# A change to a kernel

A Trainium2 kernel in Tile for eight cores. Each change is traced through the code before it is run; then its result is given, and at the end why.

## The inputs

From the reference program:

~~~python
kernel_name = 'mk_recurrent_d1_jaxref_r8_281d79'
~~~

The reference program's inputs, by name, type and shape, before any split over the cores:

~~~text
L0_attn_x: bfloat16 [16, 256, 128]
L0_attn_Wq: bfloat16 [128, 128]
L0_attn_Aq: bfloat16 [128, 8]
L0_attn_Bq: bfloat16 [8, 128]
L0_attn_Wk: bfloat16 [128, 128]
L0_attn_Ak: bfloat16 [128, 8]
L0_attn_Bk: bfloat16 [8, 128]
L0_attn_Wv: bfloat16 [128, 128]
L0_attn_Av: bfloat16 [128, 8]
L0_attn_Bv: bfloat16 [8, 128]
L0_attn_Wp: bfloat16 [128, 128]
L0_ffn_W1: bfloat16 [8, 128, 512]
L0_ffn_b1: bfloat16 [8, 512]
L0_ffn_W2: bfloat16 [8, 512, 128]
L0_ffn_b2: bfloat16 [8, 128]
L0_ffn_Wr: bfloat16 [128, 8]
L0_ffn_br: bfloat16 [8]
~~~

## The kernel

This version passes the check below.

~~~python
import numpy as np
import ml_dtypes
import concourse.bass as bass
import concourse.tile as tile
from concourse import mybir
from concourse.libnrt import PhysicalAddress, get_dma_mask_from_physical, logical_to_physical_core_id
BF = mybir.dt.bfloat16
F16 = mybir.dt.float16
F32 = mybir.dt.float32
ACTF = mybir.ActivationFunctionType
OP = mybir.AluOpType
AX = mybir.AxisListType
NEG = -1.0e30
MROW = 11
MSC = 64.0
def input_shard_spec():
    return {"L0_attn_x": (("core_a", "core_b", "hbm"), None, None)}
def _bc(ap, axis, n):
    shape = list(ap.shape)
    shape[axis] = n
    return ap.broadcast_to(shape)
def _consts():
    ident = np.eye(128)
    mask = np.where(np.arange(128)[None, :] > np.arange(128)[:, None], NEG, 0.0)
    jt = np.zeros((128, 256))
    for p in range(128):
        if p % 32 in (8, 9, 10):
            jt[p] = np.arange(256)
        if p % 32 == MROW:
            jt[p] = MSC
    start = 2.0 ** (-(2.0 ** (-(4 - 3))))
    slopes = [np.float32(start * start**i) for i in range(16)]
    al = np.zeros((128, 4), np.float32)
    for g in range(4):
        for r in range(4):
            s = np.float32(slopes[4 * g + r])
            for k in range(3):
                part = np.float32(s.astype(ml_dtypes.bfloat16))
                al[32 * r + 8 + k, g] = -part
                s = np.float32(s - part)
    rank = np.tile(8.0 - np.arange(8), (128, 1))
    return (
        np.concatenate([ident, al, rank], axis=1).astype(ml_dtypes.bfloat16),
        np.concatenate([jt, mask, mask.T], axis=1).astype(ml_dtypes.bfloat16),
    )
def kernel(tc, ins, outs):
    nc = tc.nc
    x_d = ins["L0_attn_x"]
    out = outs[0]
    ca_np, cb_np = _consts()
    ca_d = nc.inline_tensor(ca_np, name="ca")
    cb_d = nc.inline_tensor(cb_np, name="cb")
    with (
        tc.sbuf_pool(name="s", bufs=1) as s,
        tc.sbuf_pool(name="w", bufs=2) as w,
        tc.psum_pool(name="pa", bufs=2) as pa,
        tc.psum_pool(name="pf", bufs=2) as pf,
        tc.psum_pool(name="py", bufs=1) as py,
        tc.psum_pool(name="pm", bufs=1) as pm,
    ):
        x = s.tile([128, 2, 2, 128], BF, name="x")
        ca = s.tile([128, 140], BF, name="ca")
        cb = s.tile([128, 512], BF, name="cb")
        la = s.tile([128, 3, 32], BF, name="la")
        lb = s.tile([128, 128], BF, name="lb")
        wqkv = s.tile([128, 3, 128], BF, name="wqkv")
        wp = s.tile([128, 128], BF, name="wp")
        wr = s.tile([128, 8], BF, name="wr")
        br = s.tile([128, 8], BF, name="br")
        b1 = s.tile([8, 512], BF, name="b1")
        b2 = s.tile([8, 128], BF, name="b2")
        w1 = s.tile([128, 8, 512], BF, name="w1")
        w2 = s.tile([128, 8, 4, 128], BF, name="w2")
        nc.vector.memset(la[:], 0.0)
        nc.sync.dma_start(out=x[:], in_=x_d[:, :, :].rearrange("b (p c) d -> p b c d", c=2))
        nc.scalar.dma_start(out=ca[:], in_=ca_d[:, :])
        for i, n in enumerate("qkv"):
            (nc.sync, nc.sync, nc.scalar)[i].dma_start(out=la[:, i, 0:8], in_=ins["L0_attn_A" + n][:, :])
            nc.gpsimd.dma_start(out=lb[32 * i : 32 * i + 8, :], in_=ins["L0_attn_B" + n][:, :])
        for i, n in enumerate("qkv"):
            (nc.scalar, nc.sync, nc.sync)[i].dma_start(out=wqkv[:, i], in_=ins["L0_attn_W" + n][:, :])
        nc.sync.dma_start(out=wr[:], in_=ins["L0_ffn_Wr"][:, :])
        nc.sync.dma_start(out=cb[:], in_=cb_d[:, :])
        nc.gpsimd.dma_start(out=br[:], in_=_bc(ins["L0_ffn_br"][:].unsqueeze(0), 0, 128))
        nc.sync.dma_start(out=b1[:], in_=ins["L0_ffn_b1"][:, :])
        for h in range(2):
            es = slice(4 * h, 4 * h + 4)
            nc.sync.dma_start(out=w1[:, es], in_=ins["L0_ffn_W1"][es].rearrange("e d h -> d e h"))
            nc.sync.dma_start(out=w2[:, es], in_=ins["L0_ffn_W2"][es].rearrange("e (p c) d -> p e c d", c=4))
        nc.sync.dma_start(out=b2[:], in_=ins["L0_ffn_b2"][:, :])
        nc.sync.dma_start(out=wp[:], in_=ins["L0_attn_Wp"][:, :])
        ident = ca[:, 0:128]
        alb = ca[:, 128:132]
        rank = ca[:, 132:140]
        jt = cb[:, 0:256]
        mask2 = _bc(cb[:, 256:384].unsqueeze(1), 1, 2)
        maskT2 = _bc(cb[:, 384:512].unsqueeze(1), 1, 2)
        tiny = s.tile([128, 4], F32, name="tiny")
        mhalf = s.tile([128, 4], F32, name="mhalf")
        wz = s.tile([128, 512], BF, name="wz")
        every = [s.tile([128, 7, 256], BF, name=f"every{b}") for b in range(2)]
        nc.vector.memset(tiny[:], 1.0)
        nc.vector.memset(wz[:], 0.0)
        tiny3 = s.tile([128, 4], F32, name="tiny3")
        nc.scalar.activation(tiny3[:], tiny[:], ACTF.Exp)
        nc.gpsimd.memset(mhalf[:], -0.5)
        psel = s.tile([128, 16, 32], BF, name="psel")
        nc.vector.memset(psel[:], 0.0)
        nc.vector.memset(every[0][:], 0.0)
        nc.vector.memset(every[1][:, 3:7], 0.0)
        nc.gpsimd.memset(every[1][:, 0:3], 0.0)
        ones = s.tile([128, 128], BF, name="ones")
        nc.gpsimd.memset(ones[:], 1.0)
        nc.gpsimd.tensor_copy(psel[:, :, 0:8], ident.rearrange("p (h d) -> p h d", d=8))
        psel = psel[:].rearrange("p h d -> p (h d)")
        pz = py.tile([128, 512], F32, name="pz", tag="y")
        for _ in range(6):
            nc.tensor.matmul(pz[:], wz[:, 0:128], wz[:], start=True, stop=True)
        st = s.tile([128, 4, 6], F32, name="st")
        mv = s.tile([128, 4, 2], F32, name="mv")
        rstd = s.tile([128, 4], F32, name="rstd")
        xn = s.tile([128, 4, 128], F16, name="xn")
        xc = x[:].rearrange("p b c d -> p (b c) d")
        for c in range(4):
            nc.vector.bn_stats(st[:, c], xc[:, c])
        for c in range(4):
            nc.vector.bn_aggr(mv[:, c], st[:, c])
        ve = s.tile([128, 4], F32, name="ve")
        nc.vector.tensor_scalar(ve[:], mv[:, :, 1], 1e-5, None, OP.add)
        nc.gpsimd.tensor_tensor(rstd[:], ve[:], mhalf[:], OP.pow)
        nmr = s.tile([128, 1], F32, name="nmr")
        nc.vector.scalar_tensor_tensor(nmr[:], mv[:, 3:4, 0], -1.0, rstd[:, 3:4], OP.mult, OP.mult)
        nc.scalar.activation(xn[:, 3], xc[:, 3], ACTF.Identity, bias=nmr[:], scale=rstd[:, 3:4])
        for c in range(3):
            nc.vector.tensor_scalar(xn[:, c], xc[:, c], mv[:, c, 0:1], rstd[:, c : c + 1], OP.subtract, OP.mult)
        al = s.tile([128, 4], F32, name="al")
        nc.vector.tensor_copy(al[:], alb)
        aT = s.tile([96, 128], BF, name="aT")
        ps = pf.tile([96, 128], BF, name="paT", tag="f")
        nc.tensor.transpose(ps[:], la[:].rearrange("p n r -> p (n r)"), ident)
        nc.scalar.activation(aT[:], ps[:], ACTF.Copy, scale=2.0)
        xT = s.tile([128, 4, 128], BF, name="xT")
        pt = pf.tile([128, 4, 128], BF, name="pt", tag="f")
        for c in range(4):
            nc.tensor.transpose(pt[:, c], xc[:, c], ident)
        nc.scalar.copy(xT[:], pt[:])
        pab = pa.tile([128, 2, 512], F32, name="pab", tag="a")
        pav = pm.tile([128, 128], F32, name="pav", tag="m")
        for i in range(3):
            dst = pab[:, i, 0:128] if i < 2 else pav[:]
            nc.tensor.matmul(dst, aT[32 * i : 32 * i + 8, :], lb[32 * i : 32 * i + 8, :], start=True, stop=True)
        we = s.tile([128, 3, 128], F16, name="we")
        nc.vector.tensor_tensor(we[:, 0:2], pab[:, :, 0:128], wqkv[:, 0:2], OP.add)
        nc.vector.tensor_tensor(we[:, 2], pav[:], wqkv[:, 2], OP.add)
        xnT = s.tile([128, 2, 256], F16, name="xnT")
        ptn = pm.tile([128, 2, 2, 128], F32, name="ptn", tag="m")
        for c in range(4):
            nc.tensor.matmul(ptn[:, c // 2, c % 2], xn[:, c], ident, start=True, stop=True)
        pw = pa.tile([128, 2, 512], F32, name="pw", tag="a")
        nc.tensor.matmul(pw[:, 0], we[:, 0], psel, start=True, stop=True)
        nc.tensor.matmul(pw[:, 1], we[:, 1], psel, start=True, stop=True)
        pwv = pf.tile([128, 128], F32, name="pwv", tag="f")
        nc.tensor.matmul(pwv[:], we[:, 2], ident, start=True, stop=True)
        wqT = s.tile([128, 512], F16, name="wqT")
        wkT = s.tile([128, 512], F16, name="wkT")
        wvT = s.tile([128, 128], F16, name="wvT")
        nc.scalar.activation(wqT[:], pw[:, 0], ACTF.Copy, scale=1.0 / np.sqrt(8.0))
        nc.scalar.copy(wkT[:], pw[:, 1])
        nc.scalar.copy(wvT[:], pwv[:])
        nc.scalar.copy(xnT[:, 0].rearrange("d (p c) -> d p c", c=2), ptn[:, 0].rearrange("d c p -> d p c"))
        nc.vector.tensor_copy(xnT[:, 1].rearrange("d (p c) -> d p c", c=2), ptn[:, 1].rearrange("d c p -> d p c"))
        xnT2 = xnT[:].rearrange("d b t -> d (b t)")
        qT, kT = [], []
        for g in range(4):
            ps = pa.tile([128, 2, 512], F32, name="pqk", tag="a")
            nc.tensor.matmul(ps[:, 0], wqT[:, g * 128 : g * 128 + 128], xnT2, start=True, stop=True)
            nc.tensor.matmul(ps[:, 1], wkT[:, g * 128 : g * 128 + 128], xnT2, start=True, stop=True)
            qg = s.tile([128, 2, 256], F16, name=f"qT{g}")
            nc.scalar.activation(qg[:].rearrange("p b t -> p (b t)"), ps[:, 0], ACTF.Identity, bias=al[:, g : g + 1])
            kg = s.tile([128, 2, 256], F16, name=f"kT{g}")
            nc.vector.tensor_tensor(
                kg[:], ps[:, 1].rearrange("p (b t) -> p b t", b=2), _bc(jt.unsqueeze(1), 1, 2), OP.add
            )
            qT.append(qg)
            kT.append(kg)
        nm = [s.tile([128, 4, 32], BF, name=f"nm{i}") for i in range(2)]
        mT = [s.tile([128, 128], F16, name=f"mT{i}") for i in range(8)]
        for i in range(2):
            nc.gpsimd.memset(nm[i][:], 0.0)
        prl = pm.tile([128, 5, 8], F32, name="prl", tag="m")
        for c in range(4):
            nc.tensor.matmul(prl[:, c], xT[:, c], wr[:], start=True, stop=True)
        nc.tensor.matmul(prl[:, 4], ones[:], wr[:], start=True, stop=True)
        lg = s.tile([128, 5, 8], F32, name="lg")
        nc.scalar.copy(lg[:], prl[:])
        lgc = s.tile([128, 4, 8], F32, name="lgc")
        nc.gpsimd.tensor_tensor(lgc[:], _bc(mv[:, :, 0:1], 2, 8), _bc(lg[:, 4:5], 1, 4), OP.mult)
        nc.gpsimd.tensor_tensor(lgc[:], lg[:, 0:4], lgc[:], OP.subtract)
        nc.gpsimd.tensor_tensor(lgc[:], lgc[:], _bc(rstd[:].unsqueeze(2), 2, 8), OP.mult)
        nc.gpsimd.tensor_tensor(lgc[:], lgc[:], _bc(br[:].unsqueeze(1), 1, 4), OP.add)
        lmx = s.tile([128, 4], F32, name="lmx")
        nc.vector.tensor_reduce(lmx[:], lgc[:], axis=AX.X, op=OP.max)
        eqm = s.tile([128, 4, 8], F32, name="eqm")
        nc.vector.tensor_tensor(eqm[:], lgc[:], _bc(lmx[:].unsqueeze(2), 2, 8), OP.is_equal)
        nc.gpsimd.tensor_tensor(eqm[:], eqm[:], _bc(rank.unsqueeze(1), 1, 4), OP.mult)
        idx = s.tile([128, 4], BF, name="idx")
        nc.vector.tensor_reduce(idx[:], eqm[:], axis=AX.X, op=OP.max)
        pidx = pm.tile([128, 2, 2, 128], F32, name="pidx", tag="m")
        for c in range(4):
            nc.tensor.matmul(
                pidx[:, c // 2, c % 2], _bc(idx[:, c : c + 1], 1, 128), ident, start=True, stop=True
            )
        idxb = s.tile([128, 2, 256], BF, name="idxb")
        for b in range(2):
            nc.scalar.copy(idxb[:, b].rearrange("d (p c) -> d p c", c=2), pidx[:, b].rearrange("d c p -> d p c"))
        b1T = s.tile([128, 4, 8], F32, name="b1T")
        xm = s.tile([128, 8, 512], BF, name="xm")
        idxb2 = idxb[:].rearrange("d b t -> d (b t)")
        def ffn_bias():
            ps = pf.tile([128, 4, 8], F32, name="pb1", tag="f")
            b1v = b1[:].rearrange("e (p c) -> e p c", c=4)
            for c in range(4):
                nc.tensor.matmul(ps[:, c], b1v[:, :, c], ident[0:8, 0:8], start=True, stop=True)
            nc.scalar.copy(b1T[:], ps[:])
        def ffn_mask(e):
            mk = w.tile([128, 512], BF, name="mk")
            nc.vector.tensor_scalar(mk[:], idxb2, float(8 - e), None, OP.is_equal)
            nc.gpsimd.tensor_tensor(xm[:, e], mk[:], xnT2, OP.mult)
        v1 = s.tile([128, 4, 16, 9], F16, name="v1")
        nc.gpsimd.memset(v1[:], 1.0)
        def vproj():
            ps = pm.tile([128, 4, 128], F32, name="pv", tag="m")
            for c in range(4):
                nc.tensor.matmul(ps[:, c], xnT2[:, c * 128 : c * 128 + 128], wvT[:], start=True, stop=True)
            nc.scalar.copy(v1[:, :, :, 0:8], ps[:].rearrange("p c (h d) -> p c h d", d=8))
        wpT = s.tile([128, 128], BF, name="wpT")
        def wp_prep():
            ps = pf.tile([128, 128], BF, name="pwp", tag="f")
            nc.tensor.transpose(ps[:], wp[:], ident)
            nc.scalar.activation(wpT[:], ps[:], ACTF.Copy, scale=0.5)
        yT = py.tile([128, 512], F32, name="yT", tag="y")
        hq = []
        def ffn_up(n):
            e, c = divmod(n, 4)
            w1v = w1[:, e].rearrange("d (p c) -> d p c", c=4)
            ps = pf.tile([128, 512], F32, name="ph", tag="f")
            nc.tensor.matmul(ps[:], w1v[:, :, c], xm[:, e], start=True, stop=True)
            h = w.tile([128, 512], BF, name="h", bufs=4)
            if n % 5 < 3:
                nc.scalar.activation(h[:], ps[:], ACTF.Relu, bias=b1T[:, c, e : e + 1])
            else:
                nc.vector.tensor_scalar(h[:], ps[:], b1T[:, c, e : e + 1], 0.0, OP.add, OP.max)
            hq.append((e, c, h))
        def ffn_down():
            e, c, h = hq.pop(0)
            nc.tensor.matmul(yT[:], w2[:, e, c], h[:], start=(e == 0 and c == 0), stop=False)
            if e == 7 and c == 3:
                ob = _bc(ones[0:8, 0:1], 1, 512)
                nc.tensor.matmul(yT[:], b2[:], ob, start=False, stop=True)
        mx = [s.tile([128, 4, 4, 3], F32, name=f"mx{b}") for b in range(2)]
        def rows(n):
            b, g, rr = n // 8, (n // 2) % 4, n % 2
            return b, g, rr
        def s1(n):
            b, g, rr = rows(n)
            S = pa.tile([128, 2, 512], F32, name="S", tag="a")
            for k in range(2):
                r = 2 * rr + k
                q = qT[g][32 * r : 32 * r + MROW, b]
                kk = kT[g][32 * r : 32 * r + MROW, b]
                nc.tensor.matmul(S[:, k, 0:128], q[:, 0:128], kk[:, 0:128], start=True, stop=False, skip_group_check=True)
                nc.tensor.matmul(S[:, k, 128:384], q[:, 128:256], kk[:, 0:256], start=False, stop=False, skip_group_check=True)
            return S
        def diag(S, m):
            for k in range(2):
                dg = S[:, k].rearrange("p (n c) -> p n c", c=128)[:, 0:4:2]
                nc.tensor.matmul(dg, ident, m, start=False, stop=True, skip_group_check=True)
        def rowmax(n, S):
            b, g, rr = rows(n)
            diag(S, mask2)
            nc.vector.tensor_reduce(
                mx[b][:, g, 2 * rr : 2 * rr + 2, :],
                S[:, :, 0:384].rearrange("p k (n c) -> p k n c", c=128),
                axis=AX.X,
                op=OP.max,
            )
        def fold(b, g):
            i = 4 * b + g
            t = nm[i % 2]
            nc.vector.tensor_copy(t[:, :, 0], mx[b][:, g, :, 0])
            nc.vector.tensor_tensor(t[:, :, 1], mx[b][:, g, :, 1], mx[b][:, g, :, 2], OP.max)
        def fold_b(b, g):
            i = 4 * b + g
            t = nm[i % 2]
            ps = pf.tile([128, 128], BF, name="pmT", tag="f")
            nc.tensor.transpose(ps[:], t[:].rearrange("p r i -> p (r i)"), ident)
            nc.scalar.activation(mT[i][:], ps[:], ACTF.Copy, scale=-1.0 / MSC)
            for q in range(2):
                nc.sync.dma_start(
                    out=qT[g][MROW : MROW + 97 : 32, b, 128 * q : 128 * q + 128], in_=mT[i][q : q + 97 : 32, :]
                )
        o = s.tile([128, 2, 2, 128], BF, name="o")
        oT = s.tile([128, 2, 256], BF, name="oT")
        pend = {}
        po = {}
        def s2(n):
            b, g, rr = rows(n)
            S = pa.tile([128, 2, 512], F32, name="S", tag="a")
            for k in range(2):
                r = 2 * rr + k
                q = qT[g][32 * r : 32 * r + MROW + 1, b]
                kk = kT[g][32 * r : 32 * r + MROW + 1, b]
                nc.tensor.matmul(S[:, k, 0:256], kk[:, 0:128], q[:, 0:256], start=True, stop=False, skip_group_check=True)
                nc.tensor.matmul(S[:, k, 256:384], kk[:, 128:256], q[:, 128:256], start=False, stop=False, skip_group_check=True)
            return S
        def probs(n, S):
            diag(S, maskT2)
            P = w.tile([128, 2, 384], F16, name="P", bufs=3)
            nc.scalar.activation(P[:], S[:, :, 0:384], ACTF.Exp)
            pend[n] = P
        def pv(n):
            b, g, rr = rows(n)
            P = pend.pop(n)
            if n % 8 == 0:
                po[b] = pm.tile([128, 2, 16, 9], F32, name="po", tag="m")
            p = po[b]
            for k in range(2):
                hh = 4 * g + 2 * rr + k
                nc.tensor.matmul(p[:, 0, hh], P[:, k, 0:128], v1[:, 2 * b, hh], start=True, stop=True, skip_group_check=True)
                nc.tensor.matmul(p[:, 1, hh], P[:, k, 128:256], v1[:, 2 * b, hh], start=True, stop=False, skip_group_check=True)
                nc.tensor.matmul(p[:, 1, hh], P[:, k, 256:384], v1[:, 2 * b + 1, hh], start=False, stop=True, skip_group_check=True)
        def norm(b):
            p = po[b]
            rc = w.tile([128, 2, 16], F32, name="rc")
            nc.vector.reciprocal(rc[:], p[:, :, :, 8])
            nc.vector.tensor_tensor(
                o[:, b].rearrange("p q (h d) -> p q h d", d=8), p[:, :, :, 0:8], _bc(rc[:].unsqueeze(3), 3, 8), OP.mult
            )
        def norm_b(b):
            pt = pf.tile([128, 2, 128], BF, name="poT", tag="f")
            for qb in range(2):
                nc.tensor.transpose(pt[:, qb], o[:, b, qb], ident)
            nc.vector.tensor_copy(oT[:, b], pt[:].rearrange("d q t -> d (q t)"))
        th = s.tile([128, 512], F32, name="th")
        gT = s.tile([128, 2, 256], BF, name="gT")
        gt = s.tile([128, 2, 2, 128], BF, name="gt")
        def gate():
            nc.scalar.activation(th[:], yT[:], ACTF.Tanh, scale=0.5)
            nc.vector.scalar_tensor_tensor(gT[:].rearrange("d b t -> d (b t)"), th[:], 1.0, yT[:], OP.add, OP.mult)
        def gate_b():
            pt = pf.tile([128, 2, 2, 128], BF, name="pgt", tag="f")
            for b in range(2):
                gv = gT[:, b].rearrange("d (p c) -> d p c", c=2)
                for c in range(2):
                    nc.tensor.transpose(pt[:, b, c], gv[:, :, c], ident)
            nc.vector.tensor_copy(gt[:], pt[:])
        res = s.tile([128, 2, 2, 128], BF, name="res")
        def final(b):
            ps = pf.tile([128, 2, 128], F32, name="pao", tag="f")
            ov = oT[:, b].rearrange("d (p c) -> d p c", c=2)
            for c in range(2):
                nc.tensor.matmul(ps[:, c], ov[:, :, c], wpT[:], start=True, stop=True)
            t = w.tile([128, 2, 128], F32, name="t")
            nc.vector.tensor_tensor(t[:], ps[:], gt[:, b], OP.mult)
            nc.vector.tensor_tensor(res[:, b], t[:], x[:, b], OP.add)
        def send(cc, b):
            for arm in tc.SwitchCoreId([mybir.EngineType.Pool], n=256):
                base = arm.logical - arm.logical % 8
                rank_ = arm.logical % 8
                phys0 = logical_to_physical_core_id(base, arm.node_id_4) % 128
                if rank_ == 0:
                    inc = 0
                    for r in range(1, 8):
                        ph = logical_to_physical_core_id(base + r, arm.node_id_4) % 128
                        inc += bin(get_dma_mask_from_physical(ph, phys0)).count("1")
                    if b == 0:
                        cc.wait_entry_barrier(synchronizes=[e[:] for e in every])
                    cc.wait_inc(cc.sems[b], inc, acquire=[every[b][:]])
                else:
                    me = int(arm) % 128
                    pa0 = PhysicalAddress.from_phys(phys0)
                    cc.remote_dma(
                        every[b][:, rank_ - 1],
                        res[:, b].rearrange("p c d -> p (c d)"),
                        remote_sem=cc.sems[b],
                        pid=pa0.pnc,
                        routing_id=pa0.rid,
                        dma_engine_mask=get_dma_mask_from_physical(me, phys0),
                    )
        SK = 5
        N = 16
        st_ = {"f": 0}
        ffn_bias()
        def up(k):
            for _ in range(k):
                if st_["f"] < 32:
                    ffn_up(st_["f"])
                    st_["f"] += 1
        def down(keep):
            while len(hq) > keep:
                ffn_down()
        with tc.collective(replica_groups=[list(range(8))], shared_outs=[e[:] for e in every], sems=2) as cc:
            with tc.manual_schedule(engines={mybir.EngineType.PE, mybir.EngineType.Pool}):
                for e in range(8):
                    ffn_mask(e)
                for i in range(N + SK + 1):
                    j = i - SK
                    Sa = s1(i) if i < N else None
                    Sb = s2(j) if 0 <= j < N else None
                    if Sa is not None:
                        rowmax(i, Sa)
                        if i % 2 == 1:
                            fold(i // 8, (i // 2) % 4)
                    if Sb is not None:
                        probs(j, Sb)
                    if i == 0:
                        vproj()
                    if i >= 2:
                        up(1)
                        down(2)
                        up(1)
                    if i <= N and i >= 2 and i % 2 == 0:
                        fold_b((i - 2) // 8, ((i - 2) // 2) % 4)
                    if j - 1 >= 0:
                        pv(j - 1)
                        if j - 1 == 7:
                            norm(0)
                        if j - 1 == 8:
                            norm_b(0)
                    down(2)
                    if 2 <= i < SK + 2:
                        up(1)
                        down(2)
                    if st_["f"] == 32:
                        down(0)
                    if i == 2:
                        wp_prep()
                    if i == 16:
                        gate()
                    if i == 17:
                        gate_b()
                        final(0)
                norm(1)
                norm_b(1)
                final(1)
            for b in range(2):
                send(cc, b)
        orow = out[:, :, :].rearrange("b (p c) d -> p b (c d)", c=2)
        nc.sync.dma_start(out=orow[:, 0:1], in_=res[:, 0:1].rearrange("p b c d -> p b (c d)"))
        nc.sync.dma_start(out=orow[:, 2:16:2], in_=every[0][:])
        nc.scalar.dma_start(out=orow[:, 1:2], in_=res[:, 1:2].rearrange("p b c d -> p b (c d)"))
        nc.scalar.dma_start(out=orow[:, 3:9:2], in_=every[1][:, 0:3])
        nc.sync.dma_start(out=orow[:, 9:16:2], in_=every[1][:, 3:7])
~~~

## The check

Each version is built for the chip and then run in the instruction-level simulator with its race detector on. The run must end, and the outputs must be finite and agree with the reference within bounds. A version can fail by a data race, a semaphore race, a deadlock, NaN or inf, wrong values, a read of memory that it has not written, or a refusal by the build. The simulator fills memory that was never written with NaN and refuses most reads of bytes that still belong to an earlier tile. Tile gives a tile its slot at its first write; tiles of one tag take their slots in the order in which the code first writes them, while other ready work may be reordered; a deadlock over slots is found when the kernel is built.

## Change 1, to the kernel above

~~~diff
--- before.py
+++ after.py
@@ -113,121 +113,132 @@
         nc.gpsimd.memset(ones[:], 1.0)
         nc.gpsimd.tensor_copy(psel[:, :, 0:8], ident.rearrange("p (h d) -> p h d", d=8))
         psel = psel[:].rearrange("p h d -> p (h d)")
-        pz = py.tile([128, 512], F32, name="pz", tag="y")
-        for _ in range(6):
-            nc.tensor.matmul(pz[:], wz[:, 0:128], wz[:], start=True, stop=True)
-        st = s.tile([128, 4, 6], F32, name="st")
-        mv = s.tile([128, 4, 2], F32, name="mv")
-        rstd = s.tile([128, 4], F32, name="rstd")
-        xn = s.tile([128, 4, 128], F16, name="xn")
-        xc = x[:].rearrange("p b c d -> p (b c) d")
-        for c in range(4):
-            nc.vector.bn_stats(st[:, c], xc[:, c])
-        for c in range(4):
-            nc.vector.bn_aggr(mv[:, c], st[:, c])
-        ve = s.tile([128, 4], F32, name="ve")
-        nc.vector.tensor_scalar(ve[:], mv[:, :, 1], 1e-5, None, OP.add)
-        nc.gpsimd.tensor_tensor(rstd[:], ve[:], mhalf[:], OP.pow)
-        nmr = s.tile([128, 1], F32, name="nmr")
-        nc.vector.scalar_tensor_tensor(nmr[:], mv[:, 3:4, 0], -1.0, rstd[:, 3:4], OP.mult, OP.mult)
-        nc.scalar.activation(xn[:, 3], xc[:, 3], ACTF.Identity, bias=nmr[:], scale=rstd[:, 3:4])
-        for c in range(3):
-            nc.vector.tensor_scalar(xn[:, c], xc[:, c], mv[:, c, 0:1], rstd[:, c : c + 1], OP.subtract, OP.mult)
-        al = s.tile([128, 4], F32, name="al")
-        nc.vector.tensor_copy(al[:], alb)
-        aT = s.tile([96, 128], BF, name="aT")
-        ps = pf.tile([96, 128], BF, name="paT", tag="f")
-        nc.tensor.transpose(ps[:], la[:].rearrange("p n r -> p (n r)"), ident)
-        nc.scalar.activation(aT[:], ps[:], ACTF.Copy, scale=2.0)
-        xT = s.tile([128, 4, 128], BF, name="xT")
-        pt = pf.tile([128, 4, 128], BF, name="pt", tag="f")
-        for c in range(4):
-            nc.tensor.transpose(pt[:, c], xc[:, c], ident)
-        nc.scalar.copy(xT[:], pt[:])
-        pab = pa.tile([128, 2, 512], F32, name="pab", tag="a")
-        pav = pm.tile([128, 128], F32, name="pav", tag="m")
-        for i in range(3):
-            dst = pab[:, i, 0:128] if i < 2 else pav[:]
-            nc.tensor.matmul(dst, aT[32 * i : 32 * i + 8, :], lb[32 * i : 32 * i + 8, :], start=True, stop=True)
-        we = s.tile([128, 3, 128], F16, name="we")
-        nc.vector.tensor_tensor(we[:, 0:2], pab[:, :, 0:128], wqkv[:, 0:2], OP.add)
-        nc.vector.tensor_tensor(we[:, 2], pav[:], wqkv[:, 2], OP.add)
-        xnT = s.tile([128, 2, 256], F16, name="xnT")
-        ptn = pm.tile([128, 2, 2, 128], F32, name="ptn", tag="m")
-        for c in range(4):
-            nc.tensor.matmul(ptn[:, c // 2, c % 2], xn[:, c], ident, start=True, stop=True)
-        pw = pa.tile([128, 2, 512], F32, name="pw", tag="a")
-        nc.tensor.matmul(pw[:, 0], we[:, 0], psel, start=True, stop=True)
-        nc.tensor.matmul(pw[:, 1], we[:, 1], psel, start=True, stop=True)
-        pwv = pf.tile([128, 128], F32, name="pwv", tag="f")
-        nc.tensor.matmul(pwv[:], we[:, 2], ident, start=True, stop=True)
-        wqT = s.tile([128, 512], F16, name="wqT")
-        wkT = s.tile([128, 512], F16, name="wkT")
-        wvT = s.tile([128, 128], F16, name="wvT")
-        nc.scalar.activation(wqT[:], pw[:, 0], ACTF.Copy, scale=1.0 / np.sqrt(8.0))
-        nc.scalar.copy(wkT[:], pw[:, 1])
-        nc.scalar.copy(wvT[:], pwv[:])
-        nc.scalar.copy(xnT[:, 0].rearrange("d (p c) -> d p c", c=2), ptn[:, 0].rearrange("d c p -> d p c"))
-        nc.vector.tensor_copy(xnT[:, 1].rearrange("d (p c) -> d p c", c=2), ptn[:, 1].rearrange("d c p -> d p c"))
-        xnT2 = xnT[:].rearrange("d b t -> d (b t)")
-        qT, kT = [], []
-        for g in range(4):
-            ps = pa.tile([128, 2, 512], F32, name="pqk", tag="a")
-            nc.tensor.matmul(ps[:, 0], wqT[:, g * 128 : g * 128 + 128], xnT2, start=True, stop=True)
-            nc.tensor.matmul(ps[:, 1], wkT[:, g * 128 : g * 128 + 128], xnT2, start=True, stop=True)
-            qg = s.tile([128, 2, 256], F16, name=f"qT{g}")
-            nc.scalar.activation(qg[:].rearrange("p b t -> p (b t)"), ps[:, 0], ACTF.Identity, bias=al[:, g : g + 1])
-            kg = s.tile([128, 2, 256], F16, name=f"kT{g}")
-            nc.vector.tensor_tensor(
-                kg[:], ps[:, 1].rearrange("p (b t) -> p b t", b=2), _bc(jt.unsqueeze(1), 1, 2), OP.add
-            )
-            qT.append(qg)
-            kT.append(kg)
         nm = [s.tile([128, 4, 32], BF, name=f"nm{i}") for i in range(2)]
         mT = [s.tile([128, 128], F16, name=f"mT{i}") for i in range(8)]
         for i in range(2):
             nc.gpsimd.memset(nm[i][:], 0.0)
-        prl = pm.tile([128, 5, 8], F32, name="prl", tag="m")
-        for c in range(4):
-            nc.tensor.matmul(prl[:, c], xT[:, c], wr[:], start=True, stop=True)
-        nc.tensor.matmul(prl[:, 4], ones[:], wr[:], start=True, stop=True)
+        v1 = s.tile([128, 4, 16, 9], F16, name="v1")
+        pz = py.tile([128, 512], F32, name="pz", tag="y")
+        for _ in range(7):
+            nc.tensor.matmul(pz[:], wz[:, 0:128], wz[:], start=True, stop=True)
+        al = s.tile([128, 4], F32, name="al")
+        st = s.tile([128, 4, 6], F32, name="st")
+        mv = s.tile([128, 4, 2], F32, name="mv")
+        ve = s.tile([128, 4], F32, name="ve")
+        rstd = s.tile([128, 4], F32, name="rstd")
+        nmr = s.tile([128, 1], F32, name="nmr")
+        xn = s.tile([128, 4, 128], F16, name="xn")
+        xc = x[:].rearrange("p b c d -> p (b c) d")
+        aT = s.tile([96, 128], BF, name="aT")
+        xT = s.tile([128, 4, 128], BF, name="xT")
+        we = s.tile([128, 3, 128], F16, name="we")
+        wqT = s.tile([128, 512], F16, name="wqT")
+        wkT = s.tile([128, 512], F16, name="wkT")
+        wvT = s.tile([128, 128], F16, name="wvT")
+        xnT = s.tile([128, 2, 256], F16, name="xnT")
+        xnT2 = xnT[:].rearrange("d b t -> d (b t)")
         lg = s.tile([128, 5, 8], F32, name="lg")
-        nc.scalar.copy(lg[:], prl[:])
         lgc = s.tile([128, 4, 8], F32, name="lgc")
-        nc.gpsimd.tensor_tensor(lgc[:], _bc(mv[:, :, 0:1], 2, 8), _bc(lg[:, 4:5], 1, 4), OP.mult)
-        nc.gpsimd.tensor_tensor(lgc[:], lg[:, 0:4], lgc[:], OP.subtract)
-        nc.gpsimd.tensor_tensor(lgc[:], lgc[:], _bc(rstd[:].unsqueeze(2), 2, 8), OP.mult)
-        nc.gpsimd.tensor_tensor(lgc[:], lgc[:], _bc(br[:].unsqueeze(1), 1, 4), OP.add)
         lmx = s.tile([128, 4], F32, name="lmx")
-        nc.vector.tensor_reduce(lmx[:], lgc[:], axis=AX.X, op=OP.max)
         eqm = s.tile([128, 4, 8], F32, name="eqm")
-        nc.vector.tensor_tensor(eqm[:], lgc[:], _bc(lmx[:].unsqueeze(2), 2, 8), OP.is_equal)
-        nc.gpsimd.tensor_tensor(eqm[:], eqm[:], _bc(rank.unsqueeze(1), 1, 4), OP.mult)
         idx = s.tile([128, 4], BF, name="idx")
-        nc.vector.tensor_reduce(idx[:], eqm[:], axis=AX.X, op=OP.max)
-        pidx = pm.tile([128, 2, 2, 128], F32, name="pidx", tag="m")
-        for c in range(4):
-            nc.tensor.matmul(
-                pidx[:, c // 2, c % 2], _bc(idx[:, c : c + 1], 1, 128), ident, start=True, stop=True
+        idxb = s.tile([128, 2, 256], BF, name="idxb")
+        b1T = s.tile([128, 4, 8], F32, name="b1T")
+        qT = [s.tile([128, 2, 256], F16, name=f"qT{g}") for g in range(4)]
+        kT = [s.tile([128, 2, 256], F16, name=f"kT{g}") for g in range(4)]
+        with tc.manual_schedule(
+            engines={mybir.EngineType.PE, mybir.EngineType.DVE, mybir.EngineType.Activation, mybir.EngineType.Pool}
+        ):
+            for c in range(4):
+                nc.vector.bn_stats(st[:, c], xc[:, c])
+            for c in range(4):
+                nc.vector.bn_aggr(mv[:, c], st[:, c])
+            nc.vector.tensor_scalar(ve[:], mv[:, :, 1], 1e-5, None, OP.add)
+            nc.gpsimd.tensor_tensor(rstd[:], ve[:], mhalf[:], OP.pow)
+            nc.vector.tensor_copy(al[:], alb)
+            paT = pf.tile([96, 128], BF, name="paT", tag="f")
+            nc.tensor.transpose(paT[:], la[:].rearrange("p n r -> p (n r)"), ident)
+            nc.scalar.activation(aT[:], paT[:], ACTF.Copy, scale=2.0)
+            pt = pf.tile([128, 4, 128], BF, name="pt", tag="f")
+            for c in range(4):
+                nc.tensor.transpose(pt[:, c], xc[:, c], ident)
+            nc.scalar.copy(xT[:], pt[:])
+            pab = pa.tile([128, 2, 512], F32, name="pab", tag="a")
+            pav = pm.tile([128, 128], F32, name="pav", tag="m")
+            for i in range(3):
+                dst = pab[:, i, 0:128] if i < 2 else pav[:]
+                nc.tensor.matmul(dst, aT[32 * i : 32 * i + 8, :], lb[32 * i : 32 * i + 8, :], start=True, stop=True)
+            nc.vector.tensor_tensor(we[:, 0:2], pab[:, :, 0:128], wqkv[:, 0:2], OP.add)
+            pwq = pf.tile([128, 512], F32, name="pwq", tag="f")
+            nc.tensor.matmul(pwq[:], we[:, 0], psel, start=True, stop=True)
+            pwk = pf.tile([128, 512], F32, name="pwk", tag="f")
+            nc.tensor.matmul(pwk[:], we[:, 1], psel, start=True, stop=True)
+            prl = pa.tile([128, 2, 512], F32, name="prl", tag="a")
+            rl = prl[:, 0, 0:40].rearrange("p (n e) -> p n e", e=8)
+            for c in range(4):
+                nc.tensor.matmul(rl[:, c], xT[:, c], wr[:], start=True, stop=True)
+            nc.tensor.matmul(rl[:, 4], ones[:], wr[:], start=True, stop=True)
+            nc.vector.scalar_tensor_tensor(nmr[:], mv[:, 3:4, 0], -1.0, rstd[:, 3:4], OP.mult, OP.mult)
+            nc.scalar.activation(xn[:, 3], xc[:, 3], ACTF.Identity, bias=nmr[:], scale=rstd[:, 3:4])
+            for c in range(3):
+                nc.vector.tensor_scalar(xn[:, c], xc[:, c], mv[:, c, 0:1], rstd[:, c : c + 1], OP.subtract, OP.mult)
+            nc.vector.tensor_tensor(we[:, 2], pav[:], wqkv[:, 2], OP.add)
+            ptn0 = py.tile([128, 2, 128], F32, name="ptn0", tag="y")
+            ptn1 = pm.tile([128, 2, 128], F32, name="ptn1", tag="m")
+            for c in range(2):
+                nc.tensor.matmul(ptn0[:, c], xn[:, c], ident, start=True, stop=True)
+            nc.tensor.matmul(ptn1[:, 1], xn[:, 3], ident, start=True, stop=True)
+            nc.tensor.matmul(ptn1[:, 0], xn[:, 2], ident, start=True, stop=True)
+            nc.scalar.activation(wqT[:], pwq[:], ACTF.Copy, scale=1.0 / np.sqrt(8.0))
+            nc.vector.tensor_copy(wkT[:], pwk[:])
+            nc.scalar.copy(xnT[:, 0].rearrange("d (p c) -> d p c", c=2), ptn0[:].rearrange("d c p -> d p c"))
+            nc.vector.tensor_copy(xnT[:, 1].rearrange("d (p c) -> d p c", c=2), ptn1[:].rearrange("d c p -> d p c"))
+            nc.scalar.copy(lg[:], rl)
+            nc.gpsimd.tensor_tensor(lgc[:], _bc(mv[:, :, 0:1], 2, 8), _bc(lg[:, 4:5], 1, 4), OP.mult)
+            nc.gpsimd.tensor_tensor(lgc[:], lg[:, 0:4], lgc[:], OP.subtract)
+            nc.gpsimd.tensor_tensor(lgc[:], lgc[:], _bc(rstd[:].unsqueeze(2), 2, 8), OP.mult)
+            nc.gpsimd.tensor_tensor(lgc[:], lgc[:], _bc(br[:].unsqueeze(1), 1, 4), OP.add)
+            nc.gpsimd.memset(v1[:], 1.0)
+            def qk(g):
+                pool, tag = ((pf, "f"), (pf, "f")) if g % 2 == 0 else ((py, "y"), (pm, "m")), None
+                (p0, t0), (p1, t1) = pool
+                pq = p0.tile([128, 512], F32, name="pq", tag=t0)
+                pk = p1.tile([128, 512], F32, name="pk", tag=t1)
+                nc.tensor.matmul(pq[:], wqT[:, g * 128 : g * 128 + 128], xnT2, start=True, stop=True)
+                nc.tensor.matmul(pk[:], wkT[:, g * 128 : g * 128 + 128], xnT2, start=True, stop=True)
+                nc.scalar.activation(
+                    qT[g][:].rearrange("p b t -> p (b t)"), pq[:], ACTF.Identity, bias=al[:, g : g + 1]
+                )
+                nc.vector.tensor_tensor(
+                    kT[g][:], pk[:].rearrange("p (b t) -> p b t", b=2), _bc(jt.unsqueeze(1), 1, 2), OP.add
+                )
+            qk(0)
+            nc.vector.tensor_reduce(lmx[:], lgc[:], axis=AX.X, op=OP.max)
+            nc.vector.tensor_tensor(eqm[:], lgc[:], _bc(lmx[:].unsqueeze(2), 2, 8), OP.is_equal)
+            nc.gpsimd.tensor_tensor(eqm[:], eqm[:], _bc(rank.unsqueeze(1), 1, 4), OP.mult)
+            qk(1)
+            nc.vector.tensor_reduce(idx[:], eqm[:], axis=AX.X, op=OP.max)
+            pwv = pa.tile([128, 2, 512], F32, name="pwv", tag="a")
+            nc.tensor.matmul(pwv[:, 0, 0:128], we[:, 2], ident, start=True, stop=True)
+            b1v = b1[:].rearrange("e (p c) -> e p c", c=4)
+            for c in range(4):
+                nc.tensor.matmul(pwv[:, 1, 8 * c : 8 * c + 8], b1v[:, :, c], ident[0:8, 0:8], start=True, stop=True)
+            nc.scalar.copy(wvT[:], pwv[:, 0, 0:128])
+            nc.scalar.copy(b1T[:].rearrange("p c e -> p (c e)"), pwv[:, 1, 0:32])
+            pidx = pf.tile([128, 2, 2, 128], F32, name="pidx", tag="f")
+            for c in range(4):
+                nc.tensor.matmul(
+                    pidx[:, c // 2, c % 2], _bc(idx[:, c : c + 1], 1, 128), ident, start=True, stop=True
+                )
+            nc.scalar.copy(
+                idxb[:].rearrange("d b (p c) -> d b c p", c=2), pidx[:]
             )
-        idxb = s.tile([128, 2, 256], BF, name="idxb")
-        for b in range(2):
-            nc.scalar.copy(idxb[:, b].rearrange("d (p c) -> d p c", c=2), pidx[:, b].rearrange("d c p -> d p c"))
-        b1T = s.tile([128, 4, 8], F32, name="b1T")
         xm = s.tile([128, 8, 512], BF, name="xm")
         idxb2 = idxb[:].rearrange("d b t -> d (b t)")
-        def ffn_bias():
-            ps = pf.tile([128, 4, 8], F32, name="pb1", tag="f")
-            b1v = b1[:].rearrange("e (p c) -> e p c", c=4)
-            for c in range(4):
-                nc.tensor.matmul(ps[:, c], b1v[:, :, c], ident[0:8, 0:8], start=True, stop=True)
-            nc.scalar.copy(b1T[:], ps[:])
         def ffn_mask(e):
             mk = w.tile([128, 512], BF, name="mk")
             nc.vector.tensor_scalar(mk[:], idxb2, float(8 - e), None, OP.is_equal)
             nc.gpsimd.tensor_tensor(xm[:, e], mk[:], xnT2, OP.mult)
-        v1 = s.tile([128, 4, 16, 9], F16, name="v1")
-        nc.gpsimd.memset(v1[:], 1.0)
         def vproj():
             ps = pm.tile([128, 4, 128], F32, name="pv", tag="m")
             for c in range(4):
@@ -238,7 +249,7 @@
             ps = pf.tile([128, 128], BF, name="pwp", tag="f")
             nc.tensor.transpose(ps[:], wp[:], ident)
             nc.scalar.activation(wpT[:], ps[:], ACTF.Copy, scale=0.5)
-        yT = py.tile([128, 512], F32, name="yT", tag="y")
+        yacc = {}
         hq = []
         def ffn_up(n):
             e, c = divmod(n, 4)
@@ -253,6 +264,9 @@
             hq.append((e, c, h))
         def ffn_down():
             e, c, h = hq.pop(0)
+            if "y" not in yacc:
+                yacc["y"] = py.tile([128, 512], F32, name="yT", tag="y")
+            yT = yacc["y"]
             nc.tensor.matmul(yT[:], w2[:, e, c], h[:], start=(e == 0 and c == 0), stop=False)
             if e == 7 and c == 3:
                 ob = _bc(ones[0:8, 0:1], 1, 512)
@@ -345,6 +359,7 @@
         gT = s.tile([128, 2, 256], BF, name="gT")
         gt = s.tile([128, 2, 2, 128], BF, name="gt")
         def gate():
+            yT = yacc["y"]
             nc.scalar.activation(th[:], yT[:], ACTF.Tanh, scale=0.5)
             nc.vector.scalar_tensor_tensor(gT[:].rearrange("d b t -> d (b t)"), th[:], 1.0, yT[:], OP.add, OP.mult)
         def gate_b():
@@ -390,7 +405,6 @@
         SK = 5
         N = 16
         st_ = {"f": 0}
-        ffn_bias()
         def up(k):
             for _ in range(k):
                 if st_["f"] < 32:
@@ -413,7 +427,9 @@
                             fold(i // 8, (i // 2) % 4)
                     if Sb is not None:
                         probs(j, Sb)
-                    if i == 0:
+                    if i < 2:
+                        qk(i + 2)
+                    if i == 2:
                         vproj()
                     if i >= 2:
                         up(1)
~~~

### Trace

1. The diff, in order.
   - Hunk 1a: `nm`, `mT`, `v1` and most `s` tiles are declared earlier. `pz` gets 7 matmuls instead of 6.
   - Hunk 1b: the prologue goes into a `manual_schedule` over PE, DVE, Activation and Pool. `pw` becomes `pwq`/`pwk` (tag f), and `prl` moves from m to a. `ptn` becomes `ptn0` (y) and `ptn1` (m). `pidx` moves to f, `pwv` to a, and the `b1` products join `pwv`.
   - Hunk 1c: `qk(g)` replaces the projection loop, using f/f for even g and y/m for odd g. `wkT` moves to VectorE, and the two `idxb` copies become one.
   - Hunks 2 to 4: `yT` is created lazily in `yacc`, and `gate` reads it there.
   - Hunks 5 and 6: `ffn_bias()` goes. `qk(2)` and `qk(3)` run at i = 0 and 1, and `vproj` moves from i = 0 to i = 2.

2. PSUM space. Tag a is 2 slots of 2 banks, f is 2 banks, y is 1 and m is 1, so 8 banks. Each new f, y or m tile is at most 512 fp32, one bank: `pwq`, `pwk`, `pq`, `pk`, and `pidx` at 2·2·128 = 512. `prl` and `pwv` are `[128, 2, 512]`, the shape of tag a. The eight-bank total is unchanged.

3. Does the line `pool, tag = (...) if g % 2 == 0 else (...), None` parse as needed? The conditional binds tighter than the comma, so `pool` is a pair of pairs and `tag` is None. The unpacking gives (pf, f), (pf, f) for g = 0 and 2, and (py, y), (pm, m) for g = 1 and 3.

4. Engine orders in the first block.
   - PE: paT, pt, pab/pav, pwq, pwk, prl, ptn0, ptn1, pq0, pk0, pq1, pk1, pwv, b1 products, pidx.
   - ACT: aT, xT, xn3, wqT, xnT0, lg, qT0, qT1, wvT, b1T, idxb.
   - DVE: stats, ve, al, we[0:2], nmr, xn0-2, we[2], wkT, xnT1, kT0, lmx, eqm, kT1, idx.
   - Pool: rstd, four lgc, v1 memset, eqm.

5. Can these orders with the slots close a cycle?
   - Tag f: `pwq` needs paT freed by the aT copy, and `pwk` needs pt freed by xT. Both are the first ACT entries and need only PE's first transposes.
   - `pq0` needs pwq freed by wqT. In ACT wqT follows xn3, which needs nmr, which follows we[0:2], which needs only pab and wqkv. `pk0` needs wkT, after we[2] on DVE, which needs pav.
   - `pidx` needs pq0 freed by qT0, which needs PE work issued before it.

6. The remaining tags.
   - Tag m: `ptn1` needs pav freed by we[2]. That follows xn0-2, which need rstd from Pool and no PE product of ptn. `pk1` needs xnT1.
   - Tag y: `ptn0` follows pz, which only PE touches; `pq1` needs xnT0.
   - Tag a: pab and prl take the two slots; `pwv` needs pab freed by we[0:2], early.

   Every wait points to an earlier stage.

7. The router chain crosses engines: lg (ACT) → lgc (Pool) → lmx, eqm (DVE) → eqm mult (Pool) → idx (DVE) → pidx (PE) → idxb (ACT). On DVE, `lmx` stands after kT0, and kT0 needs pk0 from PE. PE reaches pk0 without idx. On ACT, lg precedes qT0 and needs only prl, issued before ptn0. The Pool v1 memset waits on nothing. No edge returns.

8. Second block, trip i = 0. `s1(0)` reads qT[0]/kT[0] and takes prl's slot, freed by lg. `qk(2)` then takes f: pq2 needs pk0's slot (kT0), and pk2 needs pidx's slot (idxb). Trip 1: S takes pwv's slot, freed by wvT and b1T; `qk(3)` takes y after pq1 (qT1) and m after pk1 (kT1). First use: `(n // 2) % 4` gives g = 2 at n = 4 and g = 3 at n = 6, later than both writes.

9. Does moved `vproj` collide on m? m runs pk3 (i = 1), pv (i = 2), then `po[0]` at j-1 = 0, i = 6. The kT3 add frees pk3 and the v1 copy frees pv. `pv(0)` at i = 6 reads v1, whose ones column came from the Pool memset and whose other columns came from the i = 2 copy. At n = 8 `po[1]` follows `norm(0)`, as written just after n = 7.

10. Is yT's first write after pq3? `ffn_up` starts at i = 2, and the first `ffn_down` comes when `hq` exceeds 2. So yT is written after i = 1, with `start=(e == 0 and c == 0)` on the first pop. From then on y holds only yT; `gate()` at i = 16 finds `yacc["y"]`. Up count: two per trip from i = 2 plus one for i = 2..6, so 5 trips give 15, and 9 more trips (i = 7..15) give 17 of the 18 possible, reaching 32 at i = 15. `down(0)` then empties the queue before `gate`.

11. Values.
   - `ptn0[:, c]` holds batch 0 from xn 0 and 1. `ptn1[:, 1]` takes xn[:, 3] and `[:, 0]` takes xn[:, 2], which is batch 1 in c order.
   - The `idxb` view "d b c p" puts pidx[b, c, p] at 2p + c, the same mapping as before.
   - `b1T` flattened (c e) matches columns `8 * c : 8 * c + 8`, with row p holding b1[e, 4p + c].
   - `rl` covers 40 columns as 5×8, and lg copies exactly those.

12. Does `start=True` several times in one bank lose data? The Trainium skill says the flag clears bits over the bank, not data, and here nothing accumulates across the products: each has start and stop. Attention groups in S are untouched.

13. Bank conflicts. ACT reads pwv bank 0 while PE may write bank 1: different banks. xnT0 and xnT1 read ptn0 and ptn1 in separate banks, and qT and kT read pq and pk in separate banks. The skill's rule forbids two engines on one bank and quadrant; no such unordered pair exists within a tile.

14. Operands. The new DVE instructions read one PSUM tensor each (wkT copy, kT add). Pool touches only SBUF, mv, lg, lgc, rstd, br, eqm, rank and v1 among others. F16 against BF products keep the old pairs. `fold_b(0, g)` writes row 11 of qT[g] by DMA at i = 2g + 2, after qk(g) each time (g = 2 at i = 6, g = 3 at i = 8), so the later full-tile activation cannot overwrite it.

15. Weighing. The riskiest new accesses are odd `qk` on y and m, between ptn, vproj and yT. `if i < 2: qk(i + 2)` followed by `if i == 2: vproj()` keep first writes in slot order. No fault emerged in slots, order, values or operands, so the forecast is that the version should pass.

Verdict before the run: it passes the check (chance of passing: 88 in 100).

### Result

The version passed the check.

## Why change 1 passed

A near version deadlocked:

~~~text
concourse.bass_interp.DeadlockException: Deadlock detected!
Tile pq_430 (needed by I-432, InstMatmult from kernel.py::207) is waiting for a slot of tag 'y' of pool 'py' (bufs=1); all of that tag's slots are held by yT_308.
If the tiles on a line above must be live at the same time, raise bufs= for their tag or give some of them another tag.
Core 0, ins I-433, InstMatmult from kernel.py::208 deadlocked waiting for instruction I-432, InstMatmult from kernel.py::207 to start in instruction I-433
Core 0, ins I-434, InstActivation from kernel.py::209 deadlocked waiting for instruction I-432, InstMatmult from kernel.py::207 to complete in instruction I-434
[cut]
~~~

From that version to this one:

~~~diff
--- before.py
+++ after.py
@@ -250,5 +250,5 @@
             nc.tensor.transpose(ps[:], wp[:], ident)
             nc.scalar.activation(wpT[:], ps[:], ACTF.Copy, scale=0.5)
-        yT = py.tile([128, 512], F32, name="yT", tag="y")
+        yacc = {}
         hq = []
         def ffn_up(n):
@@ -265,4 +265,7 @@
         def ffn_down():
             e, c, h = hq.pop(0)
+            if "y" not in yacc:
+                yacc["y"] = py.tile([128, 512], F32, name="yT", tag="y")
+            yT = yacc["y"]
             nc.tensor.matmul(yT[:], w2[:, e, c], h[:], start=(e == 0 and c == 0), stop=False)
             if e == 7 and c == 3:
@@ -357,4 +360,5 @@
         gt = s.tile([128, 2, 2, 128], BF, name="gt")
         def gate():
+            yT = yacc["y"]
             nc.scalar.activation(th[:], yT[:], ACTF.Tanh, scale=0.5)
             nc.vector.scalar_tensor_tensor(gT[:].rearrange("d b t -> d (b t)"), th[:], 1.0, yT[:], OP.add, OP.mult)
@@ -416,6 +420,4 @@
                 for i in range(N + SK + 1):
                     j = i - SK
-                    if i in (2, 4):
-                        qk(i // 2 + 1)
                     Sa = s1(i) if i < N else None
                     Sb = s2(j) if 0 <= j < N else None
@@ -426,5 +428,7 @@
                     if Sb is not None:
                         probs(j, Sb)
-                    if i == 0:
+                    if i < 2:
+                        qk(i + 2)
+                    if i == 2:
                         vproj()
                     if i >= 2:
~~~

The easiest place to break is tag y. `py` has `bufs=1`, and odd `qk(g)` takes its `pq` there while `yT` needs the same slot for the whole feed-forward sum.

`yT` is first written by the first `ffn_down`, in trip i = 2: three `up(1)` calls leave three entries in `hq`, and `down(2)` pops one. It stays live until `gate()` at i = 16. This version runs `if i < 2: qk(i + 2)`, so `qk(3)` takes y at i = 1 and releases it through the qT[3] activation before `yT` needs it.

The near version had `if i in (2, 4): qk(i // 2 + 1)`, which puts `qk(3)` at i = 4, after the first `ffn_down`. The message names the pair: `pq_430` waits for tag 'y', held by `yT_308`. PE runs in the written order inside `manual_schedule`, so I-432 stands ahead of the later `yT` matmuls that must finish before `gate()` can release the slot. That is a cycle, found while building.

The rule, that a slot goes out at first write in written order, is the stated Tile rule, and the message confirms the shortage. By that rule the early move of `qk` decides it. The lazy `yacc` tile alone likely changes nothing (not run).

The other tags also hand over in written order.

The trace in hindsight. Step 10 decided it, with steps 6 and 8: `pq1` takes y once the xnT0 copy has freed `ptn0` and gives it up after the qT1 activation, `pq3` takes it at i = 1, and the first `ffn_down` comes at i = 2. Recounted, the ups are 15 through i = 6, 31 through i = 14 and 32 at i = 15, as stated; the f, a and m slot sequences also agree with the code. The pass settles, in the build and the simulator, the doubts on slots, values and read order in steps 5 to 11. It settles nothing about the chip's bank conflicts in step 13.

To carry over. When a one-slot PSUM tag is shared between short-lived tiles and a long accumulator under a manual PE order, find the trip of the accumulator's first write and check that every short-lived tile of that tag is first written before it, or only after the accumulator's last read.
